# A change to a kernel

A Trainium2 kernel in raw Bass. Each change is traced through the code before it is run; then its result is given, and at the end why.

## The inputs

The reference program's inputs, by name, type and shape:

~~~text
x: float32 [6250, 160]
src: int32 [206250]
dst: int32 [206250]
edge_attr_4: float32 [206250, 4]
node_vec1: float32 [6250, 1]
L0_gnn_Wm_ss: float32 [64, 64]
L0_gnn_Wm_vv: float32 [32, 64]
L0_gnn_Wm_sv: float32 [64, 32]
L0_gnn_Wm_vs: float32 [32, 32]
L0_gnn_Lm_s: float32 [64, 64]
L0_gnn_Lm_v: float32 [32, 32]
L0_gnn_Wu_ss: float32 [64, 64, 64]
L0_gnn_Wu_vv: float32 [32, 32, 64]
L0_gnn_Wu_sv: float32 [64, 32, 32]
L0_gnn_Wu_vs: float32 [32, 64, 32]
L0_gnn_Lu_s: float32 [64, 64]
L0_gnn_Lu_v: float32 [32, 32]
~~~

## The kernel

This version passes the check below.

~~~python
from contextlib import ExitStack
import concourse.bass as bass
from concourse import mybir
P = 128
LANE = 4
HALF = LANE // 2
SUPER = P * HALF
SHIFT = SUPER.bit_length() - 1
BITS = P.bit_length() - 1
STEP = 13
FIRST_STEPS = (5, 12)
CHUNK_STEPS = 27
REC = 6
RING = 4
S, V = 64, 32
D = S + 3 * V
SR, VR = 2 * D, 2 * D + 3 * S
SUMS = VR + V
SUMS_A = SUMS // 2
BANK = 512
ZSS, ZU = S * S // BANK, V * V // BANK
PAIRS = ZSS // 2
SRING = URING = 2
PAIR_AT = (0, 1, 2, 1)
PRODS = 4
REGION = 17752
EPS = 1e-5
INV_SQRT3, INV8, INV_SQRT32 = 0.5773502691896258, 0.125, 0.17677669529663687
INV64, INV32, INV_SQRT2048 = 0.015625, 0.03125, 0.022097086912079608
ALU = mybir.AluOpType
ACT = mybir.ActivationFunctionType
F32, BF16 = mybir.dt.float32, mybir.dt.bfloat16
I32, U32, U16 = mybir.dt.int32, mybir.dt.uint32, mybir.dt.uint16
AX_X = mybir.AxisListType.X
ds = bass.ds
def spread(ap, axis, n):
    ap = ap.unsqueeze(axis)
    shape = list(ap.shape)
    shape[axis] = n
    return ap.to_broadcast(shape)
def gnn_kernel(nc, x, src, dst, attr, node_vec, Wm_ss, Wm_vv, Wm_sv, Wm_vs, Lm_s, Lm_v,
               Wu_ss, Wu_vv, Wu_sv, Wu_vs, Lu_s, Lu_v, out):
    N, E = x.shape[0], src.shape[0]
    NB = -(-N // P)
    NK = NB + 1 + (NB + 1) % 2
    NU = NB + NB % 2
    NTAIL = N - (NB - 1) * P
    STEPS = -(-(-(-E // P)) // STEP)
    STEPS += STEPS % 2
    COLS = STEPS * STEP
    CHUNK = CHUNK_STEPS * STEP
    chunks = []
    while not chunks or sum(chunks[-1]) < STEPS:
        at = sum(chunks[-1]) if chunks else 0
        n = FIRST_STEPS[len(chunks)] if len(chunks) < len(FIRST_STEPS) else CHUNK_STEPS
        chunks.append((at, min(n, STEPS - at)))
    FULL = E // COLS
    REST = E - FULL * COLS
    assert FULL == P - 1 and 0 < REST < COLS and NB < NU <= NK
    GROUPS = -(-(P * COLS // SUPER + NK) // (2 * RING)) * 2 * RING
    BATCHES = GROUPS // 2
    assert GROUPS % 2 == 0 and GROUPS // 2 <= BANK and NB <= BATCHES // RING
    SLOTS = GROUPS * SUPER
    table = nc.dram_tensor("edge_table", (SLOTS, REC), F32, kind="Internal").ap()
    batches_of_table = table.rearrange("(q h p j) w -> q p h (j w)", h=2, p=P, j=HALF)
    ctx = ExitStack()
    with ctx:
        def sb(name, shape, dt=F32):
            return ctx.enter_context(nc.sbuf_tensor(name, shape, dt))
        def sem(name):
            return ctx.enter_context(nc.semaphore(name))
        xall = sb("xall", [P, NU, D])
        sums = sb("sums", [P, NK, SUMS])
        residual = xall[:, NB, :]
        ident = sb("ident", [P, P])
        iota = sb("iota", [P, P])
        region = sb("region", [P, REGION])
        place = [0]
        def carve(shape, dt=F32):
            n = 1
            for d in shape:
                n *= d
            words = n if dt in (F32, I32, U32) else -(-n // 2)
            v = region[:, place[0]:place[0] + words]
            place[0] += -(-words // 8) * 8
            assert place[0] <= REGION, place[0]
            if dt is not F32:
                v = v.bitcast(dt)[:, 0:n]
            if len(shape) == 2:
                v = v.rearrange("p (a b) -> p a b", b=shape[1])
            if len(shape) == 3:
                v = v.rearrange("p (a b c) -> p a b c", b=shape[1], c=shape[2])
            return v
        group_bucket = region[:, REGION - GROUPS:REGION].bitcast(I32)
        row_i = carve([COLS], I32)
        col_i = carve([COLS], I32)
        attr_s = carve([COLS, 4])
        block_b = carve([COLS], BF16)
        slot = carve([COLS])
        ones_row = carve([CHUNK])
        same = [carve([CHUNK], U16) for _ in range(2)]
        scan = [carve([CHUNK]) for _ in range(2)]
        junk = [slot.bitcast(BF16)[:, h * COLS:(h + 1) * COLS] for h in range(2)]
        FILL = SLOTS // P // 16
        assert FILL * 16 * P == SLOTS
        W0 = FIRST_STEPS[0] * STEP
        in_sums = sums[:, :, :].rearrange("p b c -> p (b c)")
        first_same, first_keep, first_scan = [in_sums[:, n * NK * (W0 + 1):(n + 1) * NK * (W0 + 1)] for n in range(3)]
        raw_u1 = xall[:, :, :].rearrange("p b d -> p (b d)")[:, 0:V * V]
        empty = carve([FILL, REC])
        bucket_no = carve([NK])
        count = carve([NK])
        total_i = carve([NK], I32)
        groups_f = carve([NK])
        first_group = carve([NK])
        before = carve([NK])
        ones_mat = carve([P])
        lower = carve([P])
        first_col = carve([1])
        group_no = carve([GROUPS])
        started = carve([GROUPS])
        stage_rec = [carve([STEP, REC]) for _ in range(2)]
        stage_slot = [carve([STEP], I32) for _ in range(2)]
        assert place[0] <= REGION - GROUPS, place[0]
        place[0] = 0
        rec = [carve([LANE, REC]) for _ in range(RING)]
        feat = [carve([LANE, SUMS]) for _ in range(RING)]
        hot = [carve([LANE, P]) for _ in range(RING)]
        vprod = [carve([LANE, 3 * V]) for _ in range(RING)]
        WEIGHTS = S * S // 2 + V * V + V * V // P * S + 4 * D + 3 * V
        AT_WEIGHTS = REGION - GROUPS - WEIGHTS
        assert place[0] <= AT_WEIGHTS, place[0]
        place[0] = AT_WEIGHTS
        w_ss = carve([S * S // 2])
        w_u1 = carve([V * V])
        w_vv = carve([V * V // P, S])
        w_lm = carve([D])
        w_wm = carve([D])
        w_sv01 = carve([3 * V])
        w_sv2 = carve([D])
        w_lin = carve([D])
        assert place[0] == REGION - GROUPS
        flip = carve([6 * P])
        stats = carve([6])
        moments = carve([2])
        std = carve([1])
        rstd = carve([1])
        place[0] = 0
        blk_sum = carve([SUMS])
        blk_x = [carve([D]) for _ in range(2)]
        xs_low = [carve([P]) for _ in range(2)]
        xs_high = [carve([P]) for _ in range(2)]
        xv_t = [carve([P]) for _ in range(2)]
        agg = [carve([D]) for _ in range(2)]
        a0_t = [carve([P]) for _ in range(2)]
        gram = carve([V * V])
        gram_t = [carve([BANK]) for _ in range(2)]
        gtmp = carve([V * V])
        rr = [carve([D]) for _ in range(2)]
        y = [carve([D]) for _ in range(2)]
        prod_ss = [carve([BANK]) for _ in range(PRODS)]
        pair = [carve([BANK]) for _ in range(3)]
        prod_u = carve([3 * (BANK // V) * 2 * V])
        assert place[0] <= AT_WEIGHTS, place[0]
        psum = ctx.enter_context(nc.psum_tensor("psum", [P, 8, BANK], F32))
        s_passed = sem("wait_passed")
        s_pad = sem("edge_pads_cleared")
        s_edges = sem("edges_loaded")
        s_attr = sem("attributes_loaded")
        s_x = sem("x_loaded")
        s_const = sem("constants_ready")
        s_empty = sem("empty_records_ready")
        s_table = sem("table_cleared")
        s_v = sem("vector_chain")
        s_count = sem("edges_counted")
        s_prefix = sem("prefixes_ready")
        s_start = sem("group_starts_ready")
        s_startT = sem("group_starts_turned")
        s_began = sem("started_ready")
        s_gb = sem("group_buckets_summed")
        s_slots = sem("slots_ready")
        s_scan = sem("scan_chain")
        s_staged = sem("records_staged")
        s_scattered = [sem(f"records_scattered{h}") for h in range(2)]
        s_first = sem("first_piece_chain")
        s_sums0 = sem("sums_cleared")
        s_rec = [sem(f"records_loaded{r}") for r in range(RING)]
        s_xg = [sem(f"x_gathered{r}") for r in range(RING)]
        s_xd = sem("x_times_dist_ready")
        s_vp = sem("v_products_ready")
        s_xr = sem("edge_features_ready")
        s_grp = sem("group_summed")
        s_added = sem("groups_added")
        s_w = sem("weights_cleared")
        s_raw = sem("raw_weight_loaded")
        s_turned = sem("raw_weight_reordered")
        s_wload = sem("weights_loaded")
        s_wready = sem("weights_ready")
        s_blk = sem("block_staged")
        s_t = sem("block_turned")
        s_tt = sem("turned_block_copied")
        s_ag = sem("messages_summed")
        s_agc = sem("messages_copied")
        s_a0 = sem("a0_turned")
        s_a0c = sem("a0_turned_copied")
        s_zs = sem("u0_bank_ready")
        s_sfree = sem("u0_banks_used")
        s_zu = sem("u1_bank_ready")
        s_ufree = sem("u1_banks_used")
        s_pair = sem("u0_pairs_added")
        s_tree = sem("u0_tree_chain")
        s_red = sem("products_reduced")
        s_g = sem("gram_chain")
        s_gt = sem("gram_turned")
        s_gtc = sem("gram_turned_copied")
        s_u = sem("update_summed")
        s_main = sem("block_products_done")
        s_y = sem("norm_chain")
        s_var = sem("variance_ready")
        s_std = sem("deviation_ready")
        s_done = sem("block_done")
        s_store = sem("stored")
        CONSTS = 11
        block = ctx.enter_context(nc.Block())
        def weight_loads():
            for h in range(2):
                yield (w_ss[h * S:h * S + S, :].rearrange("p (z k) -> p z k", k=BANK),
                       Wu_ss.rearrange("u v w -> u (v w)").rearrange("u (z h k) -> u z h k", h=2, k=BANK)[:, :, h, :])
            yield w_vv, Wu_vv.rearrange("u v w -> (u v) w").rearrange("(c p) w -> p c w", p=P)
            yield w_lm[0:S, 0:S], Lm_s
            yield w_wm[0:S, 0:S], Wm_ss
            for i in range(2):
                yield w_sv01[S * i:S * i + S, V * i:V * i + V], Wm_sv
            yield w_sv2[0:S, S + 2 * V:D], Wm_sv
            yield w_sv2[S:S + V, 0:S], Wm_vv
            yield w_lin[0:S, 0:S], Lu_s
            for i in range(3):
                c = slice(S + V * i, S + V * i + V)
                yield w_lm[i:3 * V:3, c], Lm_v
                yield w_wm[i:3 * V:3, c], Wm_vs
                yield w_lin[i:3 * V:3, c], Lu_v
        WLOADS = len(list(weight_loads()))
        @block.sync
        def _(sp):
            sp.sem_inc(s_count, 2)
            for s in (s_scan, s_gt, s_gtc, s_main, s_done):
                sp.sem_inc(s, 1)
            sp.wait_ge(s_pad, 1)
            for tile_, dram in ((row_i, src), (col_i, dst)):
                sp.dma_start(tile_[0:FULL, :], dram[0:FULL * COLS].rearrange("(p t) -> p t", t=COLS)).then_inc(s_edges, 16)
                sp.dma_start(tile_[FULL:P, 0:REST], dram[FULL * COLS:E].rearrange("(p t) -> p t", p=1)).then_inc(s_edges, 16)
            sp.dma_start(attr_s[0:FULL, :, :], attr[0:FULL * COLS, :].rearrange("(p t) w -> p t w", t=COLS)).then_inc(s_attr, 16)
            sp.dma_start(attr_s[FULL:P, 0:REST, :], attr[FULL * COLS:E, :].rearrange("(p t) w -> p t w", p=1)).then_inc(s_attr, 16)
            sp.wait_ge(s_empty, 3)
            rows = SLOTS // P
            flat = table.rearrange("(p r) w -> p r w", r=rows)
            for c in range(rows // FILL):
                sp.dma_start(flat[:, c * FILL:(c + 1) * FILL, :], empty).then_inc(s_table, 16)
            with nc.allow_non_contiguous_dma(reason="small weights"):
                sp.dma_start(raw_u1[0:S, :], Wu_sv.rearrange("u v w -> u (v w)")).then_inc(s_raw, 16)
                sp.dma_start(raw_u1[S:P, :].rearrange("p (u w) -> p u w", w=V), Wu_vs.rearrange("u v w -> v u w")).then_inc(s_raw, 16)
            for h in range(2):
                sp.wait_ge(s_scattered[h], 16 * STEP * (STEPS // 2))
            def load_records(i):
                for r in range(RING):
                    if type(i) is not int:
                        sp.wait_ge(s_grp, (i - 1) * 2 * RING + 2 * r + 2)
                    sp.dma_start(rec[r].rearrange("p (h j) w -> p h (j w)", h=2),
                                 batches_of_table[ds(i * RING + r, 1)].rearrange("q p h f -> (q p) h f")).then_inc(s_rec[r], 16)
            load_records(0)
            sp.wait_ge(s_w, 1)
            with nc.allow_non_contiguous_dma(reason="small weights"):
                for to, frm in weight_loads():
                    sp.dma_start(to, frm).then_inc(s_wload, 16)
            sp.wait_ge(s_turned, 1)
            sp.wait_ge(s_const, CONSTS)
            sp.dma_start(xall[0:NTAIL, NB - 1, :], x[(NB - 1) * P:N, :]).then_inc(s_x, 16)
            with sp.Fori(1, NB) as i:
                load_records(i)
                sp.dma_start(xall[:, ds(i - 1, 1), :].rearrange("p o d -> p (o d)"), x[ds((i - 1) * P, P), :]).then_inc(s_x, 16)
            with sp.Fori(NB, BATCHES // RING) as i:
                load_records(i)
            pairs = NU // 2
            with sp.Fori(0, pairs - 1) as i:
                sp.wait_ge(s_done, 2 * i + 3)
                sp.dma_start(out[ds(i * 2 * P, 2 * P), :].rearrange("(b p) d -> p b d", p=P),
                             xall[:, ds(i * 2, 2), :]).then_inc(s_store, 16)
            sp.wait_ge(s_done, NU + 1)
            stores = pairs - 1
            for b in range(NU - 2, NB):
                n = min(P, N - b * P)
                sp.dma_start(out[b * P:b * P + n, :], xall[0:n, b, :]).then_inc(s_store, 16)
                stores += 1
            sp.wait_ge(s_store, 16 * stores)
        @block.gpsimd
        def _(pool):
            g = nc.gpsimd
            g.iota(iota[:, :], [[1, P]], base=0, channel_multiplier=0, allow_small_or_imprecise_dtypes=True).then_inc(s_const, 1)
            g.iota(bucket_no, [[1, NK]], base=0, channel_multiplier=0, allow_small_or_imprecise_dtypes=True).then_inc(s_const, 1)
            g.iota(group_no, [[1, GROUPS]], base=0, channel_multiplier=0, allow_small_or_imprecise_dtypes=True).then_inc(s_const, 1)
            g.memset(ones_mat, 1.0).then_inc(s_const, 1)
            g.memset(ones_row, 1.0).then_inc(s_const, 1)
            pool.wait_ge(s_const, 5)
            g.affine_select(out=lower, in_=ones_mat, pattern=[[1, P]], compare_op=ALU.is_gt, fill=0.0,
                            base=0, channel_multiplier=-1).then_inc(s_const, 1)
            g.affine_select(out=ident[:, :], in_=ones_mat, pattern=[[1, P]], compare_op=ALU.is_equal, fill=0.0,
                            base=0, channel_multiplier=-1).then_inc(s_const, 1)
            g.memset(xall[:, NB - 1, :], 0.0).then_inc(s_const, 1)
            g.memset(residual[:, :], 2.0).then_inc(s_const, 1)
            pool.wait_ge(s_const, 9)
            g.affine_select(out=residual[:, 0:S], in_=residual[:, 0:S], pattern=[[-1, S]], compare_op=ALU.is_equal, fill=0.0,
                            base=0, channel_multiplier=1).then_inc(s_const, 1)
            residual_v = residual[:, S:D].rearrange("p (i w) -> p i w", i=3)
            g.affine_select(out=residual_v, in_=residual_v, pattern=[[-1, 3], [-3, V]], compare_op=ALU.is_equal, fill=0.0,
                            base=0, channel_multiplier=1).then_inc(s_const, 1)
            pool.wait_ge(s_table, 16 * (SLOTS // P // FILL))
            with pool.Fori(0, STEPS // 2) as i:
                for h in range(2):
                    pool.wait_ge(s_staged, i * 2 + h + 1)
                    pool.sem_inc(s_passed, 1)
                    for j in range(STEP):
                        g.indirect_dma_start(
                            out=table, out_offset=bass.IndirectOffsetOnAxis(ap=stage_slot[h][:, j:j + 1].bitcast(U32), axis=0),
                            in_=stage_rec[h][:, j, :], in_offset=None).then_inc(s_scattered[h], 16)
            with pool.Fori(0, BATCHES // RING) as i:
                for r in range(RING):
                    pool.wait_ge(s_rec[r], i * 16 + 16)
                    pool.sem_inc(s_passed, 1)
                    for j in range(LANE):
                        g.indirect_dma_start(
                            out=feat[r][:, j, 0:D], out_offset=None, in_=x,
                            in_offset=bass.IndirectOffsetOnAxis(ap=rec[r][:, j, 4:5].bitcast(U32), axis=0)).then_inc(s_xg[r], 16)
            with pool.Fori(0, NU // 2) as i:
                for p in range(2):
                    xv = blk_x[p][:, S:D].rearrange("p (u i) -> p u i", i=3)
                    a1 = agg[p][:, S:D].rearrange("p (i v) -> p i v", i=3)
                    b = i * 2 + p
                    def add_pair(k):
                        if k == 0:
                            pool.wait_ge(s_tree, b * 4 + 4)
                        if k == 3:
                            pool.wait_ge(s_tree, b * 4 + 5)
                        pool.wait_ge(s_sfree, b * ZSS + 2 * k + 2 + SRING)
                        g.tensor_tensor(pair[PAIR_AT[k]], prod_ss[2 * k % PRODS], prod_ss[2 * k % PRODS + 1], ALU.add).then_inc(s_pair, 1)
                    gm, gt = gram.rearrange("p (u v) -> p u v", v=V), gtmp.rearrange("p (u v) -> p u v", v=V)
                    pool.wait_ge(s_agc, b + 1)
                    pool.wait_ge(s_gt, b * 2 + 1)
                    for c in range(3):
                        if c == 2:
                            add_pair(1)
                            pool.wait_ge(s_g, b * 5 + 3)
                        g.tensor_tensor(gt if c else gm, spread(xv[:, :, c], 2, V), spread(a1[:, c, :], 1, V), ALU.mult).then_inc(s_g, 1)
                        if c:
                            if c == 2:
                                pool.wait_ge(s_pair, b * PAIRS + 2 + PRODS // 2)
                                g.tensor_tensor(pair[0], pair[0], pair[1], ALU.add).then_inc(s_tree, 1)
                            add_pair(2 * c - 2)
                            pool.wait_ge(s_g, b * 5 + 2 * c)
                            g.tensor_tensor(gm, gm, gt, ALU.add).then_inc(s_g, 1)
                    add_pair(3)
        @block.scalar
        def _(act):
            a = nc.scalar
            act.wait_ge(s_attr, 32)
            act.wait_ge(s_edges, 64)
            def stage(i):
                for h in range(2):
                    cols = ds(i * 2 * STEP + h * STEP, STEP)
                    act.wait_ge(s_slots, i * 2 + h + 1)
                    if type(i) is not int:
                        act.wait_ge(s_scattered[h], i * 16 * STEP)
                    a.activation(stage_rec[h][:, :, 0:4], attr_s[:, cols, :], ACT.Copy)
                    a.activation(stage_rec[h][:, :, 4].bitcast(I32), col_i[:, cols], ACT.Copy)
                    a.activation(stage_rec[h][:, :, 5], row_i[:, cols], ACT.Copy)
                    a.activation(stage_slot[h], slot[:, cols], ACT.Copy).then_inc(s_staged, 1)
            stage(0)
            with act.Fori(1, STEPS // 2) as i:
                stage(i)
            act.wait_ge(s_raw, 32)
            act.wait_ge(s_w, 1)
            a.activation(w_u1.rearrange("p (w v) -> p w v", v=V), raw_u1.rearrange("p (v w) -> p w v", w=V), ACT.Copy,
                         scale=INV_SQRT2048).then_inc(s_turned, 1)
            def times_dist(i):
                for r in range(RING):
                    act.wait_ge(s_xg[r], i * 16 * LANE + 16 * LANE)
                    for j in range(LANE):
                        last = a.activation(feat[r][:, j, D:2 * D], feat[r][:, j, 0:D], ACT.Copy, scale=rec[r][:, j, 3:4])
                    last.then_inc(s_xd, 1)
            with act.Fori(0, BATCHES // RING // 2) as i:
                times_dist(i)
            act.wait_ge(s_wload, 16 * WLOADS)
            a.activation(w_ss, w_ss, ACT.Copy, scale=INV64)
            a.activation(w_vv, w_vv, ACT.Copy, scale=INV_SQRT3 * INV32)
            a.activation(w_sv01, w_sv01, ACT.Copy, scale=INV8)
            a.activation(w_sv2[0:S, :], w_sv2[0:S, :], ACT.Copy, scale=INV8)
            a.activation(w_sv2[S:S + V, :], w_sv2[S:S + V, :], ACT.Copy, scale=INV_SQRT3 * INV_SQRT32)
            for w in (w_lm, w_wm, w_lin):
                a.activation(w[0:S, 0:S], w[0:S, 0:S], ACT.Copy, scale=INV8)
                last = a.activation(w[0:3 * V, S:D], w[0:3 * V, S:D], ACT.Copy, scale=INV_SQRT32)
            last.then_inc(s_wready, 1)
            with act.Fori(BATCHES // RING // 2, BATCHES // RING) as i:
                times_dist(i)
            act.wait_ge(s_added, GROUPS + 2 * RING)
            act.wait_ge(s_x, 16 * NB)
            for h in range(2):
                for z in (xs_low[h][S:P, :], xs_high[h][0:S, :], a0_t[h][0:S, :]):
                    a.activation(z, ident[0:S, :], ACT.Copy, scale=0.0)
            def multiply(b, p, *banks):
                for n in banks:
                    act.wait_ge(s_pair, b * PAIRS + n // 2 + 1)
                    act.wait_ge(s_zs, b * ZSS + n + 1)
                    for k in range(BANK // S):
                        at = n * (BANK // S) + k
                        last = a.activation(prod_ss[n % PRODS][:, k * S:(k + 1) * S], psum[:, n % SRING, k * S:(k + 1) * S], ACT.Copy,
                                            scale=agg[p][:, at:at + 1])
                    last.then_inc(s_sfree, 1)
            def stage_block(b, p):
                if not (type(b) is int and b == 0):
                    act.wait_ge(s_t, b)
                a.activation(blk_sum, sums[:, ds(b, 1), :].rearrange("p o c -> p (o c)"), ACT.Copy)
                if not (type(b) is int and b == 0):
                    act.wait_ge(s_main, b)
                a.activation(blk_x[p], xall[:, ds(b, 1), :].rearrange("p o c -> p (o c)"), ACT.Copy).then_inc(s_blk, 1)
            def copy_turned(b, p):
                act.wait_ge(s_t, b + 1)
                a.activation(xs_low[p][0:S, :], psum[0:S, 5, 3 * P:BANK], ACT.Copy)
                a.activation(xs_high[p][S:P, :], psum[0:S, 5, 3 * P:BANK], ACT.Copy)
                a.activation(flip[:, 0:P], psum[:, 5, 2 * P:3 * P], ACT.Copy)
                a.activation(flip[0:S, P:3 * P], psum[0:S, 5, 0:2 * P], ACT.Copy)
                a.activation(flip[0:3 * V, 3 * P:6 * P], psum[0:3 * V, 4, 0:3 * P], ACT.Copy)
                a.activation(xv_t[p][0:3 * V, :], psum[0:3 * V, 4, 3 * P:BANK], ACT.Copy).then_inc(s_tt, 1)
            def copy_messages(b, p):
                act.wait_ge(s_ag, b + 1)
                if not (type(b) is int and b == 0):
                    act.wait_ge(s_sfree, (b - 1) * ZSS + SRING)
                a.activation(agg[p], psum[:, 6, 0:D], ACT.Copy).then_inc(s_agc, 1)
            def copy_a0(b, p):
                act.wait_ge(s_a0, b + 1)
                a.activation(a0_t[p][S:P, :], psum[0:S, 6, D:D + P], ACT.Copy).then_inc(s_a0c, 1)
            def gram_copies(b):
                for h in range(2):
                    act.wait_ge(s_gt, b * 2 + h + 2)
                    a.activation(gram_t[h], psum[:, 4 + h, :], ACT.Copy).then_inc(s_gtc, 1)
            def deviation(b):
                act.wait_ge(s_var, b + 1)
                a.activation(std, moments[:, 1:2], ACT.Sqrt).then_inc(s_std, 1)
            def block_(b, p, before=True, before2=True, after=True):
                act.wait_ge(s_agc, b + 1)
                multiply(b, p, 0, 1)
                if before:
                    gram_copies(b - 1)
                multiply(b, p, 2)
                if after:
                    stage_block(b + 1, 1 - p)
                if before2:
                    deviation(b - 2)
                multiply(b, p, 3, 4)
                if after:
                    copy_turned(b + 1, 1 - p)
                multiply(b, p, 5)
                if after:
                    copy_messages(b + 1, 1 - p)
                multiply(b, p, 6)
                if after:
                    copy_a0(b + 1, 1 - p)
                multiply(b, p, 7)
            a.activation(std, ident[:, 0:1], ACT.Sqrt)
            stage_block(0, 0)
            copy_turned(0, 0)
            copy_messages(0, 0)
            copy_a0(0, 0)
            block_(0, 0, False, False)
            block_(1, 1, True, False)
            with act.Fori(1, NU // 2 - 1) as i:
                block_(i * 2, 0)
                block_(i * 2 + 1, 1)
            block_(NU - 2, 0)
            block_(NU - 1, 1, after=False)
            gram_copies(NU - 1)
            deviation(NU - 2)
            deviation(NU - 1)
        @block.vector
        def _(dve):
            v = nc.vector
            for t, w in ((row_i, NB * P), (col_i, 0)):
                last = v.memset(t[:, REST:COLS], w)
            v.memset(attr_s[:, REST:COLS, :], 0.0).then_inc(s_pad, 1)
            v.memset(empty, 0.0).then_inc(s_empty, 1)
            dve.wait_ge(s_empty, 1)
            v.memset(empty[:, :, 5], -1.0).then_inc(s_empty, 2)
            dve.wait_ge(s_edges, 64)
            v.tensor_scalar(slot.bitcast(I32), row_i, BITS, None, ALU.arith_shift_right).then_inc(s_v, 1)
            dve.wait_ge(s_v, 1)
            v.tensor_copy(block_b, slot.bitcast(I32)).then_inc(s_v, 1)
            v.tensor_scalar(row_i, row_i, P - 1, None, ALU.bitwise_and).then_inc(s_v, 1)
            dve.wait_ge(s_v, 3)
            dve.wait_ge(s_const, CONSTS)
            with dve.Fori(0, NK // 2) as k:
                for h in range(2):
                    dve.wait_ge(s_count, 2 * k + h + 1)
                    v.tensor_scalar(junk[h], block_b, bucket_no[:, ds(2 * k + h, 1)], 0.0, ALU.is_equal, ALU.add,
                                    accum_out=count[:, ds(2 * k + h, 1)]).then_inc(s_count, 1)
            dve.wait_ge(s_prefix, 1)
            v.tensor_copy(total_i, psum[:, 0, 0:NK]).then_inc(s_v, 1)
            dve.wait_ge(s_v, 4)
            v.tensor_scalar(total_i, total_i, SUPER - 1, None, ALU.add).then_inc(s_v, 1)
            dve.wait_ge(s_v, 5)
            v.tensor_scalar(total_i, total_i, SHIFT, None, ALU.arith_shift_right).then_inc(s_v, 1)
            dve.wait_ge(s_v, 6)
            v.tensor_copy(groups_f, total_i).then_inc(s_v, 1)
            dve.wait_ge(s_v, 7)
            v.tensor_tensor_scan(first_group, ones_mat[:, 0:NK], groups_f, 0.0, ALU.mult, ALU.add).then_inc(s_v, 1)
            dve.wait_ge(s_v, 8)
            v.tensor_tensor(first_group, first_group, groups_f, ALU.subtract).then_inc(s_start, 1)
            dve.wait_ge(s_start, 1)
            v.tensor_scalar(before, psum[:, 0, NK:2 * NK], -1.0, None, ALU.add).then_inc(s_v, 1)
            dve.wait_ge(s_v, 9)
            v.scalar_tensor_tensor(out=before, in0=first_group, scalar=float(SUPER), in1=before,
                                   op0=ALU.mult, op1=ALU.add).then_inc(s_v, 1)
            dve.wait_ge(s_startT, 1)
            v.tensor_copy(first_col[0:NK, :], psum[0:NK, 1, 0:1]).then_inc(s_v, 1)
            dve.wait_ge(s_v, 11)
            v.tensor_scalar(started[0:NK, :], group_no[0:NK, :], first_col[0:NK, 0:1], None, ALU.is_ge).then_inc(s_began, 1)
            dve.wait_ge(s_gb, 1)
            v.tensor_scalar(group_bucket.rearrange("p (h q) -> p h q", h=2), psum[:, 2:4, 0:GROUPS // 2], -1.0, None, ALU.add).then_inc(s_v, 1)
            rows0 = [t.rearrange("p (k c) -> p k c", c=W0 + 1) for t in (first_same, first_keep, first_scan)]
            same0, keep0, scan0 = rows0
            v.memset(first_keep, 1.0).then_inc(s_first, 1)
            v.tensor_tensor(same0[:, :, 1:], spread(block_b[:, 0:W0], 1, NK), spread(bucket_no, 2, W0), ALU.is_equal)
            dve.wait_ge(s_v, 10)
            v.tensor_copy(same0[:, :, 0], before)
            dve.wait_ge(s_first, 1)
            v.memset(keep0[:, :, 0], 0.0).then_inc(s_first, 1)
            dve.wait_ge(s_first, 2)
            v.tensor_tensor_scan(first_scan, first_keep, first_same, 0.0, ALU.mult, ALU.add).then_inc(s_first, 1)
            dve.wait_ge(s_first, 3)
            v.tensor_copy(before, scan0[:, :, W0])
            v.tensor_tensor(same0[:, :, 1:], same0[:, :, 1:], scan0[:, :, 1:], ALU.mult).then_inc(s_first, 1)
            dve.wait_ge(s_first, 4)
            v.tensor_reduce(slot[:, 0:W0], same0[:, :, 1:].rearrange("p k c -> p c k"), AX_X, ALU.add).then_inc(s_first, 1)
            dve.wait_ge(s_first, 5)
            v.engine_nop().then_inc(s_slots, FIRST_STEPS[0])
            for c, (step0, steps) in enumerate(chunks[1:]):
                width = steps * STEP
                cols = slice(step0 * STEP, step0 * STEP + width)
                with dve.Fori(0, NK // 2) as k:
                    n = k * 8 + c * 4 * NK + 1
                    dve.wait_ge(s_scan, n)
                    for h in range(2):
                        v.tensor_scalar(same[h][:, 0:width], block_b[:, cols], bucket_no[:, ds(k * 2 + h, 1)], None, ALU.is_equal).then_inc(s_scan, 1)
                    for h in range(2):
                        dve.wait_ge(s_scan, n + 1 + h)
                        v.tensor_tensor_scan(scan[h][:, 0:width], ones_row[:, 0:width], same[h][:, 0:width], before[:, ds(k * 2 + h, 1)], ALU.mult, ALU.add).then_inc(s_scan, 1)
                    for h in range(2):
                        dve.wait_ge(s_scan, n + 3 + 3 * h)
                        dve.sem_inc(s_passed, 1)
                        v.tensor_copy(before[:, ds(k * 2 + h, 1)], scan[h][:, width - 1:width]).then_inc(s_scan, 1)
                        v.copy_predicated(slot[:, cols], same[h][:, 0:width], scan[h][:, 0:width]).then_inc(s_scan, 1)
                dve.wait_ge(s_scan, (c + 1) * 4 * NK + 1)
                v.engine_nop().then_inc(s_slots, steps)
            v.memset(sums[:, :, :], 0.0).then_inc(s_sums0, 1)
            dve.wait_ge(s_sums0, 1)
            v.engine_nop().then_inc(s_added, 2 * RING)
            for h in range(2):
                dve.wait_ge(s_scattered[h], 16 * STEP * (STEPS // 2))
            for t in (w_lm, w_wm, w_sv01, w_sv2, w_lin):
                last = v.memset(t, 0.0)
            last.then_inc(s_w, 1)
            def batch(i, r, add=lambda h: None):
                x_dist, s_r, v_r = feat[r][:, :, 0:2 * D], feat[r][:, :, SR:VR], feat[r][:, :, VR:SUMS]
                dve.wait_ge(s_xg[r], i * 16 * LANE + 16 * LANE)
                v.tensor_tensor(vprod[r].rearrange("p j (u i) -> p j u i", i=3),
                                x_dist[:, :, S:D].rearrange("p j (u i) -> p j u i", i=3),
                                spread(rec[r][:, :, 0:3], 2, V), ALU.mult).then_inc(s_vp, 1)
                add(0)
                v.tensor_tensor(s_r.rearrange("p j (i u) -> p j i u", u=S), spread(x_dist[:, :, 0:S], 2, 3),
                                spread(rec[r][:, :, 0:3], 3, S), ALU.mult)
                v.tensor_tensor(hot[r], spread(iota[:, :], 1, LANE), spread(rec[r][:, :, 5], 2, P), ALU.is_equal)
                dve.wait_ge(s_vp, i * RING + r + 1)
                v.tensor_reduce(v_r, vprod[r].rearrange("p j (u i) -> p j u i", i=3), AX_X, ALU.add).then_inc(s_xr, 1)
                add(1)
            def add_group(q, r, h):
                bucket = dve.value_load(group_bucket[0:1, ds(2 * q + h, 1)], min_val=0, max_val=NK - 1)
                dve.wait_ge(s_grp, 2 * q + h + 1)
                dve.wait_ge(s_added, 2 * q + h + 2 * RING)
                to = sums[:, ds(bucket, 1), :].rearrange("p o (z c) -> p (o z) c", c=SUMS_A)
                bank = 4 * (r % 2) + 2 * h
                v.tensor_tensor(to, to, psum[:, bank:bank + 2, 0:SUMS_A], ALU.add).then_inc(s_added, 1)
            for r in range(RING):
                if r < 2:
                    batch(0, r)
                else:
                    batch(0, r, lambda h: add_group(r - 2, r - 2, h))
            with dve.Fori(1, BATCHES // RING) as i:
                for r in range(RING):
                    batch(i, r, lambda h: add_group(i * RING + r - 2, (r - 2) % RING, h))
            for q in (BATCHES - 2, BATCHES - 1):
                for h in range(2):
                    add_group(q, q % RING, h)
            dve.wait_ge(s_added, GROUPS + 2 * RING)
            v.engine_nop().then_inc(s_sfree, SRING)
            v.engine_nop().then_inc(s_ufree, URING)
            v.engine_nop().then_inc(s_pair, PRODS // 2)
            v.engine_nop().then_inc(s_tree, 4)
            dve.wait_ge(s_wready, 1)
            v.tensor_tensor(w_lin[0:3 * V, :], w_lin[0:3 * V, :], residual[0:3 * V, :], ALU.add).then_inc(s_wready, 1)
            def add_last_pairs(b):
                dve.wait_ge(s_pair, b * PAIRS + PAIRS + PRODS // 2)
                v.tensor_tensor(pair[2], pair[2], pair[1], ALU.add).then_inc(s_tree, 1)
            def add_halves(b):
                dve.wait_ge(s_tree, b * 4 + 6)
                v.tensor_tensor(pair[0], pair[0], pair[2], ALU.add).then_inc(s_tree, 1)
            def sum_u0(b, p):
                dve.wait_ge(s_tree, b * 4 + 7)
                v.tensor_reduce(rr[p][:, 0:S], pair[0].rearrange("p (v w) -> p w v", w=S), AX_X, ALU.add).then_inc(s_tree, 1)
            def add_terms(b, p, first=False):
                dve.wait_ge(s_tree, b * 4 + 8)
                if not first:
                    dve.wait_ge(s_done, b)
                dve.wait_ge(s_u, b + 1)
                v.tensor_tensor(y[p], psum[:, 7, 0:D], rr[p], ALU.add).then_inc(s_y, 1)
            def norm_stats(b, p):
                dve.wait_ge(s_y, b * 4 + 1)
                v.bn_stats(stats, y[p]).then_inc(s_y, 1)
            def norm_moments(b):
                dve.wait_ge(s_y, b * 4 + 2)
                dve.sem_inc(s_passed, 1)
                v.bn_aggr(moments, stats).then_inc(s_y, 1)
            def add_eps(b):
                dve.wait_ge(s_y, b * 4 + 3)
                v.tensor_scalar(moments[:, 1:2], moments[:, 1:2], EPS, None, ALU.add).then_inc(s_var, 1)
            def invert_deviation(b):
                dve.wait_ge(s_std, b + 1)
                v.reciprocal(rstd, std).then_inc(s_y, 1)
            def normalize(b, p):
                dve.wait_ge(s_y, b * 4 + 4)
                to = xall[:, ds(b, 1), :].rearrange("p o c -> p (o c)")
                v.tensor_scalar(to[:, 0:S], y[p][:, 0:S], moments[:, 0:1], rstd, ALU.subtract, ALU.mult)
                v.tensor_scalar(to[:, S:D].rearrange("p (w i) -> p i w", i=3), y[p][:, S:D].rearrange("p (i w) -> p i w", i=3),
                                moments[:, 0:1], rstd, ALU.subtract, ALU.mult).then_inc(s_done, 1)
            def multiply_u1(b, p, z):
                k = z % 2
                other = blk_x[p][:, S:D].rearrange("p (u i) -> p i u", i=3) if k else \
                    agg[p][:, S:D].rearrange("p (i v) -> p i v", i=3)
                to = prod_u.rearrange("p (i w k) -> p i w k", i=3, k=2 * V)[:, :, :, k * V:(k + 1) * V]
                dve.wait_ge(s_zu, b * 2 * ZU + z + 1)
                for i in range(3):
                    last = v.tensor_tensor(to[:, i], psum[:, 2 + z % URING, :].rearrange("p (w k) -> p w k", k=V),
                                           spread(other[:, i], 1, BANK // V), ALU.mult)
                last.then_inc(s_ufree, 1)
            def reduce_u1(b, p, n, signal):
                rr1 = rr[p][:, S:D].rearrange("p (i w) -> p i w", w=V)
                W1 = BANK // V
                dve.wait_ge(s_ufree, b * 2 * ZU + URING + 2 * n + 2)
                v.tensor_reduce(rr1[:, :, n * W1:(n + 1) * W1], prod_u.rearrange("p (i w k) -> p i w k", i=3, k=2 * V), AX_X,
                                ALU.add).then_inc(signal, 1)
            def block_(b, p, before=True, before2=True):
                c, cp = b - 1, 1 - p
                dve.wait_ge(s_agc, b + 1)
                dve.wait_ge(s_main, b + 1)
                multiply_u1(b, p, 0)
                if before2:
                    norm_moments(b - 2)
                multiply_u1(b, p, 1)
                if before2:
                    add_eps(b - 2)
                if before:
                    add_last_pairs(c)
                reduce_u1(b, p, 0, s_red)
                if before:
                    add_halves(c)
                dve.wait_ge(s_red, b + 1)
                multiply_u1(b, p, 2)
                if before2:
                    invert_deviation(b - 2)
                if before:
                    sum_u0(c, cp)
                multiply_u1(b, p, 3)
                if before2:
                    normalize(b - 2, p)
                if before:
                    add_terms(c, cp, not before2)
                reduce_u1(b, p, 1, s_main)
                if before:
                    norm_stats(c, cp)
            block_(0, 0, False, False)
            block_(1, 1, True, False)
            with dve.Fori(1, NU // 2) as i:
                block_(i * 2, 0)
                block_(i * 2 + 1, 1)
            norm_moments(NU - 2)
            add_eps(NU - 2)
            invert_deviation(NU - 2)
            normalize(NU - 2, 0)
            dve.wait_ge(s_main, NU + 1)
            add_last_pairs(NU - 1)
            add_halves(NU - 1)
            sum_u0(NU - 1, 1)
            add_terms(NU - 1, 1)
            norm_stats(NU - 1, 1)
            norm_moments(NU - 1)
            add_eps(NU - 1)
            invert_deviation(NU - 1)
            normalize(NU - 1, 1)
        @block.tensor
        def _(pe):
            t = nc.tensor
            pe.wait_ge(s_const, CONSTS)
            pe.wait_ge(s_count, NK + 2)
            t.matmul(psum[:, 0, 0:NK], ones_mat, count, start=True, stop=True)
            t.matmul(psum[:, 0, NK:2 * NK], lower, count, start=True, stop=True).then_inc(s_prefix, 1)
            pe.wait_ge(s_start, 1)
            t.transpose(psum[0:NK, 1, 0:P], first_group, ident[:, :]).then_inc(s_startT, 1)
            pe.wait_ge(s_began, 1)
            for h in range(2):
                last = t.matmul(psum[:, 2 + h, 0:GROUPS // 2], ones_mat[0:NK, :],
                                started[0:NK, h * GROUPS // 2:(h + 1) * GROUPS // 2], start=True, stop=True)
            last.then_inc(s_gb, 1)
            with pe.Fori(0, BATCHES // RING) as i:
                for r in range(RING):
                    q = i * RING + r
                    pe.wait_ge(s_xr, q + 1)
                    pe.wait_ge(s_xd, q + 1)
                    for h in range(2):
                        pe.wait_ge(s_added, 2 * q + h + 2 * RING - 3)
                        for z in range(2):
                            for j in range(HALF):
                                last = t.matmul(psum[:, 4 * (r % 2) + 2 * h + z, 0:SUMS_A], hot[r][:, h * HALF + j, :],
                                                feat[r][:, h * HALF + j, z * SUMS_A:(z + 1) * SUMS_A],
                                                start=(j == 0), stop=(j == HALF - 1), skip_group_check=True)
                        last.then_inc(s_grp, 1)
            pe.wait_ge(s_wready, 2)
            pe.wait_ge(s_added, GROUPS + 2 * RING)
            weight_of = [(w_sv01, S, D), (w_lm[:, 0:S], 0, S), (w_wm[:, 0:S], 0, S), (w_lm[:, S:D], S, D), (w_wm[:, S:D], S, D), (w_sv2, 0, D)]
            turned = [(P, 2 * D, 5, 2 * P, 0), (S, 0, 5, 0, P), (S, D, 5, P, 2 * P), (3 * V, S, 4, 0, 3 * P),
                      (3 * V, D + S, 4, P, 4 * P), (3 * V, 2 * D + 2 * S, 4, 2 * P, 5 * P)]
            def turn(b, p):
                pe.wait_ge(s_blk, b + 1)
                for rows, c, bank, to, _ in turned:
                    t.transpose(psum[0:rows, bank, to:to + P], blk_sum[:, c:c + rows], ident[:, :])
                t.transpose(psum[0:S, 5, 3 * P:4 * P], blk_x[p][:, 0:S], ident[:, :])
                t.transpose(psum[0:3 * V, 4, 3 * P:4 * P], blk_x[p][:, S:D], ident[:, :]).then_inc(s_t, 1)
            def messages(b, p):
                pe.wait_ge(s_tt, b + 1)
                for n, (rows, _, _, _, at) in enumerate(turned):
                    w, c0, c1 = weight_of[n]
                    last = t.matmul(psum[:, 6, c0:c1], flip[0:rows, at:at + P], w[0:rows, :],
                                    start=(n == 0), stop=(n == len(turned) - 1), skip_group_check=True)
                last.then_inc(s_ag, 1)
            def turn_a0(b, p):
                pe.wait_ge(s_const, CONSTS)
                pe.wait_ge(s_agc, b + 1)
                t.transpose(psum[0:S, 6, D:D + P], agg[p][:, 0:S], ident[:, :]).then_inc(s_a0, 1)
            def product_s(b, p, *banks):
                for n in banks:
                    pe.wait_ge(s_sfree, b * ZSS + n + 1)
                    t.matmul(psum[:, n % SRING, :], (xs_high if n % 2 else xs_low)[p], w_ss[:, n // 2 * BANK:(n // 2 + 1) * BANK],
                             start=True, stop=True).then_inc(s_zs, 1)
            def product_u(b, p, z):
                n, k = z // 2, z % 2
                if k:
                    pe.wait_ge(s_a0c, b + 1)
                pe.wait_ge(s_ufree, b * 2 * ZU + z + 1)
                t.matmul(psum[:, 2 + z % URING, :], (a0_t if k else xs_low)[p], w_u1[:, n * BANK:(n + 1) * BANK],
                         start=True, stop=True).then_inc(s_zu, 1)
            def turn_gram(b):
                pe.wait_ge(s_g, b * 5 + 5)
                for c in range(8):
                    last = t.transpose(psum[:, 4 + c // 4, c % 4 * P:c % 4 * P + P], gram[:, c * P:(c + 1) * P], ident[:, :])
                    if c % 4 == 3:
                        last.then_inc(s_gt, 1)
            def other_terms(b, p, first_block=False):
                if not first_block:
                    pe.wait_ge(s_y, (b - 1) * 4 + 1)
                pe.wait_ge(s_gtc, b * 2 + 3)
                to = psum[:, 7, 0:D]
                t.matmul(to[:, 0:S], xs_low[p][0:S, :], w_lin[0:S, 0:S], start=True, stop=False, skip_group_check=True)
                t.matmul(to[:, S:D], xv_t[p][0:3 * V, :], w_lin[0:3 * V, S:D], start=False, stop=False, skip_group_check=True)
                for c in range(8):
                    last = t.matmul(to[:, 0:S], gram_t[c // 4][:, c % 4 * P:c % 4 * P + P], w_vv[:, c, :],
                                    start=False, stop=(c == 7), skip_group_check=True)
                last.then_inc(s_u, 1)
            def block_(b, p, before=True, after=True, first_before=False):
                product_s(b, p, 0)
                product_u(b, p, 1)
                product_s(b, p, 1)
                if before:
                    turn_gram(b - 1)
                product_s(b, p, 2, 3)
                if before:
                    other_terms(b - 1, 1 - p, first_before)
                product_s(b, p, 4)
                product_u(b, p, 2)
                if after:
                    turn(b + 1, 1 - p)
                product_u(b, p, 3)
                product_s(b, p, 5)
                if after:
                    messages(b + 1, 1 - p)
                product_s(b, p, 6)
                if after:
                    turn_a0(b + 1, 1 - p)
                    product_u(b + 1, 1 - p, 0)
                product_s(b, p, 7)
            turn(0, 0)
            messages(0, 0)
            turn_a0(0, 0)
            product_u(0, 0, 0)
            block_(0, 0, False)
            block_(1, 1, first_before=True)
            with pe.Fori(1, NU // 2 - 1) as i:
                block_(i * 2, 0)
                block_(i * 2 + 1, 1)
            block_(NU - 2, 0)
            block_(NU - 1, 1, after=False)
            turn_gram(NU - 1)
            other_terms(NU - 1, 1)
_INS = ['x', 'src', 'dst', 'edge_attr_4', 'node_vec1', 'L0_gnn_Wm_ss', 'L0_gnn_Wm_vv', 'L0_gnn_Wm_sv', 'L0_gnn_Wm_vs',
        'L0_gnn_Lm_s', 'L0_gnn_Lm_v', 'L0_gnn_Wu_ss', 'L0_gnn_Wu_vv', 'L0_gnn_Wu_sv', 'L0_gnn_Wu_vs', 'L0_gnn_Lu_s',
        'L0_gnn_Lu_v']
def kernel(**inputs):
    import numpy as _np
    import concourse.bacc as _bacc
    from concourse import mybir as _mybir
    from concourse.bass_utils import run_bass_kernel_spmd as _run
    nc = _bacc.Bacc("TRN2", target_bir_lowering=False, num_devices=1)
    arrays, args = {}, []
    for name in _INS:
        a = _np.ascontiguousarray(inputs[name])
        arrays[f"in_{name}_dram"] = a
        args.append(nc.dram_tensor(f"in_{name}_dram", a.shape, _mybir.dt.from_np(a.dtype), kind="ExternalInput").ap())
    out = nc.dram_tensor("out_0_dram", inputs['x'].shape, _mybir.dt.float32, kind="ExternalOutput").ap()
    gnn_kernel(nc, *args, out)
    r = _run(nc, [arrays], core_ids=[0])
    return r.results[0]["out_0_dram"]
~~~

## The check

Each version is built for the chip and then run in the instruction-level simulator with its race detector on. The run must end, and the outputs must be finite and agree with the reference within bounds. A version can fail by a data race, a semaphore race, a deadlock, NaN or inf, wrong values, a read of memory that it has not written, or a refusal by the build. The simulator fills memory that was never written with NaN and refuses most reads of bytes that still belong to an earlier tile. The race detector takes semaphore waits and drains, with what follows from them, as order. Queue order serves between TensorE's matmuls and transposes, except in the row-tile case below; on another engine it does not order a compute instruction's write after an earlier compute instruction's read, whatever the distance. It also counts as data races, when nothing orders them, two engines on one PSUM bank and 32-partition quadrant, reads included; two matmuls from different row tiles of one tiling mode into one bank and quadrant; and two Pool instructions in which different Q7 cores both read or both write the same 16 partitions, the cores being counted from each operand's start partition. A wait on an engine's compute instruction covers its earlier compute instructions. Most reads of SBUF or PSUM bytes last written under another tensor's name are refused, padding included.

## Change 1, to the kernel above

~~~diff
--- before.py
+++ after.py
@@ -208,6 +208,7 @@
         s_zu = sem("u1_bank_ready")
         s_ufree = sem("u1_banks_used")
         s_pair = sem("u0_pairs_added")
+        s_half = sem("first_pairs_summed")
         s_tree = sem("u0_tree_chain")
         s_red = sem("products_reduced")
         s_g = sem("gram_chain")
@@ -337,9 +338,11 @@
                     b = i * 2 + p
                     def add_pair(k):
                         if k == 0:
-                            pool.wait_ge(s_tree, b * 4 + 4)
+                            pool.wait_ge(s_tree, b * 3 + 2)
+                        if k == 2:
+                            pool.wait_ge(s_tree, b * 3 + 3)
                         if k == 3:
-                            pool.wait_ge(s_tree, b * 4 + 5)
+                            pool.wait_ge(s_half, b + 1)
                         pool.wait_ge(s_sfree, b * ZSS + 2 * k + 2 + SRING)
                         g.tensor_tensor(pair[PAIR_AT[k]], prod_ss[2 * k % PRODS], prod_ss[2 * k % PRODS + 1], ALU.add).then_inc(s_pair, 1)
                     gm, gt = gram.rearrange("p (u v) -> p u v", v=V), gtmp.rearrange("p (u v) -> p u v", v=V)
@@ -353,7 +356,7 @@
                         if c:
                             if c == 2:
                                 pool.wait_ge(s_pair, b * PAIRS + 2 + PRODS // 2)
-                                g.tensor_tensor(pair[0], pair[0], pair[1], ALU.add).then_inc(s_tree, 1)
+                                g.tensor_tensor(pair[0], pair[0], pair[1], ALU.add).then_inc(s_half, 1)
                             add_pair(2 * c - 2)
                             pool.wait_ge(s_g, b * 5 + 2 * c)
                             g.tensor_tensor(gm, gm, gt, ALU.add).then_inc(s_g, 1)
@@ -601,20 +604,21 @@
             v.engine_nop().then_inc(s_sfree, SRING)
             v.engine_nop().then_inc(s_ufree, URING)
             v.engine_nop().then_inc(s_pair, PRODS // 2)
-            v.engine_nop().then_inc(s_tree, 4)
+            v.engine_nop().then_inc(s_tree, 3)
             dve.wait_ge(s_wready, 1)
             v.tensor_tensor(w_lin[0:3 * V, :], w_lin[0:3 * V, :], residual[0:3 * V, :], ALU.add).then_inc(s_wready, 1)
             def add_last_pairs(b):
                 dve.wait_ge(s_pair, b * PAIRS + PAIRS + PRODS // 2)
                 v.tensor_tensor(pair[2], pair[2], pair[1], ALU.add).then_inc(s_tree, 1)
             def add_halves(b):
-                dve.wait_ge(s_tree, b * 4 + 6)
-                v.tensor_tensor(pair[0], pair[0], pair[2], ALU.add).then_inc(s_tree, 1)
+                dve.wait_ge(s_half, b + 1)
+                dve.wait_ge(s_tree, b * 3 + 4)
+                v.tensor_tensor(pair[2], pair[2], pair[0], ALU.add).then_inc(s_tree, 1)
             def sum_u0(b, p):
-                dve.wait_ge(s_tree, b * 4 + 7)
-                v.tensor_reduce(rr[p][:, 0:S], pair[0].rearrange("p (v w) -> p w v", w=S), AX_X, ALU.add).then_inc(s_tree, 1)
+                dve.wait_ge(s_tree, b * 3 + 5)
+                v.tensor_reduce(rr[p][:, 0:S], pair[2].rearrange("p (v w) -> p w v", w=S), AX_X, ALU.add).then_inc(s_tree, 1)
             def add_terms(b, p, first=False):
-                dve.wait_ge(s_tree, b * 4 + 8)
+                dve.wait_ge(s_tree, b * 3 + 6)
                 if not first:
                     dve.wait_ge(s_done, b)
                 dve.wait_ge(s_u, b + 1)
@@ -661,20 +665,20 @@
                 multiply_u1(b, p, 0)
                 if before2:
                     norm_moments(b - 2)
+                if before:
+                    add_last_pairs(c)
                 multiply_u1(b, p, 1)
                 if before2:
                     add_eps(b - 2)
                 if before:
-                    add_last_pairs(c)
+                    add_halves(c)
                 reduce_u1(b, p, 0, s_red)
                 if before:
-                    add_halves(c)
+                    sum_u0(c, cp)
                 dve.wait_ge(s_red, b + 1)
                 multiply_u1(b, p, 2)
                 if before2:
                     invert_deviation(b - 2)
-                if before:
-                    sum_u0(c, cp)
                 multiply_u1(b, p, 3)
                 if before2:
                     normalize(b - 2, p)
~~~

### Trace

**Step 1. The diff, hunk by hunk.**
- Semaphores: adds `s_half`.
- Pool `add_pair`: k=0 waits `s_tree` at 3b+2 (was 4b+4), k=2 gains a wait at 3b+3, and k=3 waits `s_half` at b+1 (was `s_tree` 4b+5).
- Pool's `pair[0] += pair[1]` increments `s_half` instead of `s_tree`.
- Vector: the initial `s_tree` increment is 3, not 4.
- `add_halves` waits `s_half` and `s_tree` 3b+4, and writes `pair[2]`. `sum_u0` waits 3b+5 and reads `pair[2]`. `add_terms` waits 3b+6.
- Vector `block_`: `add_last_pairs(c)` moves before `multiply_u1(b, p, 1)`, `add_halves(c)` before the first `reduce_u1`, and `sum_u0(c)` before the `s_red` wait.

**Step 2. Counts of `s_tree`.** Only Vector increments it now: 3 by `engine_nop`, then `add_last_pairs(b)` gives 3b+4, `add_halves(b)` 3b+5 and `sum_u0(b)` 3b+6. For b=0 these are 4, 5, 6, for b=1 they are 7, 8, 9, and for the last block b=NU-1 they are 3NU+1 to 3NU+3. The waits 3b+4, 3b+5 and 3b+6 each name exactly the preceding operation. The old version mixed Pool and Vector increments here; in the new one `s_tree` and `s_half` have one incrementing engine each, so no two different increments of theirs can meet one wait.

**Step 3. Counts of `s_half`.** Pool adds one per block, with no initial value. After block b the value is b+1. Both waits, in `add_pair(3)` and `add_halves(b)`, ask for b+1. In Pool's own order the increment at c=2 comes before `add_pair(3)`, so the self-wait is satisfiable.

**Step 4. Is each write of `pair[0]` ordered?** `add_pair(0)` of block b waits 3b+2. For b=0 that is 2, and the nop has given 3. For b=1 it is 5, which is `add_halves(0)`, the last reader of `pair[0]` now that `sum_u0` reads `pair[2]`. The in-place Pool addition waits `s_pair` at 4b+4. The initial 2, 4b from earlier blocks and two pairs of this block make exactly 4b+4, so both of its operands are complete. `add_halves` reads `pair[0]` after `s_half` b+1. Ordered.

**Step 5. Is each write of `pair[1]` ordered?** `add_pair(1)` of block b overwrites what `add_last_pairs(b-1)` read (3b+1). Pool has already passed 3b+2 in `add_pair(0)`, which is later. `add_pair(3)` overwrites what the Pool half-sum read; the Trainium skill says consecutive Pool instructions are no barrier between cores, yet the `s_half` wait covers this. Closed by `pool.wait_ge(s_half, b + 1)`.

**Step 6. Is each write of `pair[2]` ordered?** `add_pair(2)` of block b must follow `sum_u0(b-1)`, which ends at 3(b-1)+6 = 3b+3, the added wait. For b=0 the value 3 comes from the nop. `add_last_pairs(b)` waits `s_pair` 4b+6, which is 2+4b+4, all four pairs. It updates `pair[2]` in place; `add_halves` waits for it, and so does `sum_u0` for `add_halves`. The result is still (p0+p1)+(p2+p3) of the half-sums, with only operand order swapped, so the values hold.

**Step 7. Does the earlier `sum_u0(c, cp)` overwrite `rr[cp][:, 0:S]` too soon?** Its last reader is `add_terms(c-2, cp)`, in Vector block c-1. `norm_stats(c-2)` in that same block waits `s_y` at (c-2)*4+1, which is that read's increment. The move within block b does not lose this. The other part of `rr` is touched by `reduce_u1`, whose buffer is `rr[p]`, not `rr[cp]`.

**Step 8. Do the moves drop cover for `prod_u`, `moments` or `rstd`?** `multiply_u1(b,p,0)` still follows `s_main` b+1. The same wait covers `normalize(b-3)`, which precedes `reduce_u1(b-1,..,1)` on Vector. `s_red` b+1 still stands before `multiply_u1(b,p,2)`. None of these waits sat in the moved functions.

**Step 9. Did something rely on Pool's old, later wait for `sum_u0(b-1)`?** The scalar engine's rewrite of `agg` and `blk_x` uses `s_pair`, `s_main`, `s_ag` and `s_sfree`. `stage_block(b+1)` follows `multiply(b,p,2)`, which waits `s_pair` 4b+2, meaning all pairs of b-1 and hence all Pool reads of block b-1. `copy_messages(b+1)` follows `messages`, behind `product_u(b,p,3)`, which waits `s_ufree` 4b+4, later than every Vector read of b-1. `prod_ss` reuse is by `s_pair`. No dependence on `rr` passes through Pool.

**Step 10. Can the earlier `add_last_pairs(b-1)` deadlock?** It needs Pool's `add_pair(3)` of b-1, so `s_sfree` 8(b-1)+10, which is `multiply(b-1, 7)`. That needs `product_s(b-1,p,7)` on TensorE, queued after `product_u(b,..,0)`, which waits `s_ufree` 4b+1: 2 initial plus 4b-1 multiplies, the last being `multiply_u1(b-1,..,2)`, finished in Vector block b-1. `turn_a0(b)` waits for `s_agc` b+1, a scalar copy in its block b-1. Nothing there needs `multiply_u1(b,..,1)`.
The scalar engine in block b-1 needs `add_eps(b-3)`, issued in Vector block b-1, and `multiply(b-1,4)` needs `add_pair(0)` of b-1, hence `add_halves(b-2)`, also in Vector block b-1 before its reduce. `add_pair(2)` of b-1 needs `sum_u0(b-2)`, there before `multiply_u1(b-1,..,2)`. Pool's `s_gt` 2(b-1)+1 needs `turn_gram(b-2)`, earlier on TensorE. No cycle.

**Step 11. Block b itself.** `multiply_u1(b,..,1)` needs `product_u(b,..,1)`, behind `product_s(b,..,0)` with `s_sfree` 8b+1, `multiply(b-1,6)`: done. `invert_deviation(b-2)` needs `deviation`, after `multiply(b,..,2)` with `s_pair` 4b+2, met by block b-1's pairs. That wait does not need a pair of block b.

**Step 12. Ends.** `block_(0)` skips the tree; `block_(1)` runs it for c=0 with `s_pair` 6, `s_half` 1 and `s_tree` 4. The tail after `s_main` NU+1 runs `add_last_pairs(NU-1)` and the rest in order; Pool's last `add_pair(2)` waits 3(NU-1)+3, given by `sum_u0(NU-2)` in Vector block NU-1.

**Step 13. Build rules.** All operands are fp32 SBUF tiles already used by the same engines. One more semaphore keeps the count below the 256 on the core, of which some are reserved. No memory is added, and `pair[2]` is written by `add_pair(2)` before any read.

**Step 14. Weighing.** No fault remains. The riskiest new access is Pool's overwrite of `pair[2]` against the moved reduction, closed by `pool.wait_ge(s_tree, b * 3 + 3)`. The forecast is that the version will pass.

Verdict before the run: it passes the check (chance of passing: 95 in 100).

### Result

The version passed the check.

## Why change 1 passed

A near version failed with a semaphore race:

~~~text
SemaphoreRace: Pool (I-538) increments semaphore 152:u0_tree_chain from 8 to 9 and is not ordered after DVE (I-2384)'s wait for it >= 8, which can be met by DVE (I-2373) (incremented it to 8) and also by this update: on hardware the wait may pass after either.
~~~

From that version to this one (the hunks that bear on the fault; 2 others are left out):

~~~diff
--- before.py
+++ after.py
@@ -338,9 +339,9 @@
                     def add_pair(k):
                         if k == 0:
-                            pool.wait_ge(s_tree, b * 4 + 3)
+                            pool.wait_ge(s_tree, b * 3 + 2)
                         if k == 2:
-                            pool.wait_ge(s_tree, b * 4 + 4)
+                            pool.wait_ge(s_tree, b * 3 + 3)
                         if k == 3:
-                            pool.wait_ge(s_tree, b * 4 + 5)
+                            pool.wait_ge(s_half, b + 1)
                         pool.wait_ge(s_sfree, b * ZSS + 2 * k + 2 + SRING)
                         g.tensor_tensor(pair[PAIR_AT[k]], prod_ss[2 * k % PRODS], prod_ss[2 * k % PRODS + 1], ALU.add).then_inc(s_pair, 1)
@@ -356,5 +357,5 @@
                             if c == 2:
                                 pool.wait_ge(s_pair, b * PAIRS + 2 + PRODS // 2)
-                                g.tensor_tensor(pair[0], pair[0], pair[1], ALU.add).then_inc(s_tree, 1)
+                                g.tensor_tensor(pair[0], pair[0], pair[1], ALU.add).then_inc(s_half, 1)
                             add_pair(2 * c - 2)
                             pool.wait_ge(s_g, b * 5 + 2 * c)
@@ -611,11 +612,12 @@
                 v.tensor_tensor(pair[2], pair[2], pair[1], ALU.add).then_inc(s_tree, 1)
             def add_halves(b):
-                dve.wait_ge(s_tree, b * 4 + 6)
+                dve.wait_ge(s_half, b + 1)
+                dve.wait_ge(s_tree, b * 3 + 4)
                 v.tensor_tensor(pair[2], pair[2], pair[0], ALU.add).then_inc(s_tree, 1)
             def sum_u0(b, p):
-                dve.wait_ge(s_tree, b * 4 + 7)
+                dve.wait_ge(s_tree, b * 3 + 5)
                 v.tensor_reduce(rr[p][:, 0:S], pair[2].rearrange("p (v w) -> p w v", w=S), AX_X, ALU.add).then_inc(s_tree, 1)
             def add_terms(b, p, first=False):
-                dve.wait_ge(s_tree, b * 4 + 8)
+                dve.wait_ge(s_tree, b * 3 + 6)
                 if not first:
                     dve.wait_ge(s_done, b)
~~~

The change lets Pool start block b's tree earlier: `add_pair(0)` now waits only for `add_halves(b-1)` (`b * 3 + 2`), not for `sum_u0(b-1)`. Pool's `pair[0] + pair[1]` can therefore finish before `sum_u0(b-1)`. That is harmless because `sum_u0` reads `pair[2]`, not `pair[0]`, and because the sum increments `s_half`, which leaves `s_tree` to Vector alone.

The near version has the same early start (`b * 4 + 3`) but keeps that sum on `s_tree`. From 4, block 0 gives 5 (Pool), 6, 7 and 8 (`sum_u0(0)`); block 1's Pool sum gives 9. `add_terms(0)` waits for 8. Pool has waited only for 7, and its wait for 8 in `add_pair(2)` comes after the sum. So 7 plus Pool's increment could meet the wait before `rr` is reduced. The message names this pattern: Pool's update from 8 to 9 against a Vector wait for 8. That these are block 1's sum and `add_terms(0)` follows from the counts.

The original kernel shared `s_tree` too, but `pool.wait_ge(s_tree, b * 4 + 4)` in `add_pair(0)` put `sum_u0(b-1)` before Pool's increment. The deciding rule is that an increment which a wait did not count, and which could also meet that wait, must be ordered after that wait or after the increments that it counted; in the near version Pool's increment is ordered after neither.

`pair[2]` is kept by the wait `b * 3 + 3`.

On a chip. No chip run of this version is shown, and a pass in the simulator leaves that open.

The trace in hindsight. The forecast was right. Step 2 decided it: it recounted `s_tree` as 3b+4, 3b+5, 3b+6 from one engine and noted that Pool and Vector had shared it before. Steps 3 to 6 closed the buffer orders with the right values: `s_half` b+1, `s_pair` 4b+4 and 4b+6, and the `s_tree` waits. Step 14 ranks the `pair[2]` overwrite as riskiest; the near run shows the shared counter as the place that breaks, which step 2 had closed without naming the relaxed `add_pair(0)` wait as what the split answers. The pass settles, for the simulator, the deadlock doubts of steps 10 and 11 and the `rr` order of step 7.

To carry over. When a wait is relaxed so that one engine may run ahead, recount every semaphore which that engine increments jointly with another: an earlier increment may now meet a wait meant for the other engine's, unless it is still ordered after that wait or after the increments that the wait counts, or the two have separate semaphores.
